# A change to a kernel

A Trainium2 kernel in raw Bass. Each change is traced through the code before it is run; then its result is given, and at the end why.

## The inputs

From the reference program:

~~~python
kernel_name = 'mk_seq_preln_d1_jaxref_r8_dae108'
_drawn_inputs = setup_inputs
def setup_inputs(seed: int=0):
    np.random.seed(seed)
    _w = jnp.asarray
    def _L0_attn_setup():
        import jax, jax.numpy as jnp
        import numpy as np
        HIDDEN = 512
        HEADS = 32
        D_K = HIDDEN // HEADS
        key = jax.random.key(seed)
        ks = jax.random.split(key, 5)
        scale = 1.0 / np.sqrt(HIDDEN)
        x = jax.random.normal(ks[0], (2, 256, HIDDEN), dtype=jnp.float32)
        w_q = jax.random.uniform(ks[1], (HIDDEN, HIDDEN), jnp.float32, -scale, scale)
        w_k = jax.random.uniform(ks[2], (HIDDEN, HIDDEN), jnp.float32, -scale, scale)
        w_v = jax.random.uniform(ks[3], (HIDDEN, HIDDEN), jnp.float32, -scale, scale)
        w_o = jax.random.uniform(ks[4], (HIDDEN, HIDDEN), jnp.float32, -scale, scale)
        return {'x': x, 'w_q': w_q, 'w_k': w_k, 'w_v': w_v, 'w_o': w_o}
    _L0_attn_in = _L0_attn_setup()
    def _L0_ffn_setup():
        import jax, jax.numpy as jnp
        import numpy as np
        H, F, E, K = (512, 800, 8, 2)
        B, S = (1, 64)
        key = jax.random.key(seed)
        k0, k1, k2, k3, k4 = jax.random.split(key, 5)
        x = jax.random.normal(k0, (B, S, H), dtype=jnp.float32)
        gate_w = jax.random.normal(k1, (E, H), dtype=jnp.float32) * 0.02
        w1 = jax.random.normal(k2, (E, F, H), dtype=jnp.float32) * 0.02
        w3 = jax.random.normal(k3, (E, F, H), dtype=jnp.float32) * 0.02
        w2 = jax.random.normal(k4, (E, H, F), dtype=jnp.float32) * 0.02
        return {'x': x, 'gate_w': gate_w, 'w1': w1, 'w2': w2, 'w3': w3}
    _L0_ffn_in = _L0_ffn_setup()
    _d = {'L0_attn_x': _L0_attn_in['x'], 'L0_attn_w_q': _L0_attn_in['w_q'], 'L0_attn_w_k': _L0_attn_in['w_k'], 'L0_attn_w_v': _L0_attn_in['w_v'], 'L0_attn_w_o': _L0_attn_in['w_o'], 'L0_ffn_gate_w': _L0_ffn_in['gate_w'], 'L0_ffn_w1': _L0_ffn_in['w1'], 'L0_ffn_w2': _L0_ffn_in['w2'], 'L0_ffn_w3': _L0_ffn_in['w3']}
    _x0 = _d['L0_attn_x']
    _d['L0_attn_x'] = jax.random.normal(jax.random.fold_in(jax.random.key(seed), 1), (2, 512, 512), dtype=_x0.dtype)
    del _x0
    return _d
def setup_inputs(seed=0):
    import zlib
    import numpy as np
    out = dict(_drawn_inputs(seed))
    spreads = {}
    factors = {'L0_attn_w_q': 5.831,
     'L0_attn_w_k': 4.907,
     'L0_attn_w_v': 3.023,
     'L0_attn_w_o': 3.0,
     'L0_ffn_gate_w': 3.956,
     'L0_ffn_w1': 3.502,
     'L0_ffn_w2': 3.421,
     'L0_ffn_w3': 3.413}
    for name, (base, spread) in spreads.items():
        noise = np.random.default_rng([zlib.crc32(name.encode()), seed]).standard_normal(out[name].shape)
        drawn = base * np.exp(spread * noise) if base else spread * noise
        out[name] = jnp.asarray(drawn.astype(out[name].dtype))
    for name, factor in factors.items():
        out[name] = (out[name] * factor).astype(out[name].dtype)
    return out
~~~

## The kernel

This version passes the check below. Parts that the changes do not touch are left out, as marked.

~~~python
import concourse.bass as bass
from concourse import mybir
from contextlib import ExitStack
P = 128
B, S, HID = 2, 512, 512
NH, D = 32, 16
T = B * S
NT = T // P
TPB = S // P
HC = HID // P
E, F, TOPK = 8, 800, 2
FC = -(-F // P)
# ... lines 13 to 20 left out
BLOCK = 32
RING = 4
SUBS = 3
CAP_0 = 2 * P
CAP = 302
# ... lines 26 to 29 left out
MT = E + EXTRA
THIRDS = sum(c > 2 * P for c in CAPS)
LAST = E - 1
AHEAD = 28
# ... lines 34 to 39 stand in the diff
LOADS = ((0, 2), (2, 4), (4, NU))
W13 = (FC - 1) * UNIT + TUNIT
PARTS = 3
EPS = 1e-5
def moe_layer(nc: bass.Bass, x, wq, wk, wv, wo, gw, w13, w2, w2t, out):
    f32, f32r, bf16 = mybir.dt.float32, mybir.dt.float32r, mybir.dt.bfloat16
    fp16 = mybir.dt.float16
    i32, u32 = mybir.dt.int32, mybir.dt.uint32
    ALU, ACT, AX = mybir.AluOpType, mybir.ActivationFunctionType, mybir.AxisListType
    xn2_dram = nc.dram_tensor("xn2_rows", [1 + T, HID], f32, kind="Internal").ap()
    ctx = ExitStack()
    with ctx:
        def sem(name):
            return ctx.enter_context(nc.semaphore(name))
        def sb(c, name, shape, dt=f32):
            return c.enter_context(nc.sbuf_tensor(name, shape, dt))
        ident = sb(ctx, "ident", [P, P])
# ... lines 57 to 62 left out
        neg_max = sb(ctx, "neg_max", [P, 2, BLOCK], f32r)
        max_rows = sb(ctx, "max_rows", [P, 2, BLOCK], f32r)
# ... lines 65 to 68 left out
        full_at = sb(ctx, "full_at", [P, E, SUBS])
        key_bias = sb(ctx, "key_bias", [P, E])
        cap_bias = sb(ctx, "cap_bias", [P, E])
        row_of = sb(ctx, "row_of", [P, P])
        tokens_0 = sb(ctx, "tokens_0", [P, NT])
        from_row_0 = sb(ctx, "from_row_0", [P, 2], u32)
# ... lines 75 to 80 stand in the diff
        q_lo = sb(proj, "q_lo", [P, NT, S], f32r)
        k_hi = sb(proj, "k_hi", [P, NT, S], f32r)
        k_lo = sb(proj, "k_lo", [P, NT, S], f32r)
# ... lines 84 to 94 left out
        w_hi, w_lo = zip(*((sb(pro, f"w{n}_hi", [P, HC, HID], f32r), sb(pro, f"w{n}_lo", [P, HC, HID], f32r))
# ... lines 96 to 129 left out
        xn2 = sb(ctx, "xn2", [P, NT, HID])
# ... lines 131 to 133 left out
        xg, y_sb = xn2[:, 0:SUBS, :], xn2[:, SUBS:2 * SUBS, :]
        yT = x1[:, :, :].rearrange("p t h -> p (t h)")[:, 0:HC * CAP].rearrange("p (h t) -> p h t", h=HC)
        xgT_hi = sb(ctx, "xgT_hi", [P, HC, CAP], f32r)
        xgT_lo = sb(ctx, "xgT_lo", [P, HC, CAP], f32r)
# ... lines 138 to 142 left out
        second = sb(ctx, "second", [P, NT])
# ... lines 144 to 163 left out
        first = sb(ctx, "first", [P, E])
# ... lines 165 to 181 left out
        weight_of = sb(ctx, "weight_of", [P, TOPK, NT, PARTS, NSUB], bf16)
        w_rest = sb(ctx, "w_rest", [P, 2, TOPK, NT])
        weight_parts = sb(ctx, "weight_parts", [P, PARTS, NSUB])
# ... lines 185 to 194 stand in the diff
        more_i = sb(ctx, "more_i", [P, 1], i32)
        new_f = sb(ctx, "new_f", [P, MT])
        new_i = sb(ctx, "new_i", [P, MT], i32)
        ps4 = ctx.enter_context(nc.psum_tensor("ps4", [P, 4, 512], f32))
        ps2 = ctx.enter_context(nc.psum_tensor("ps2", [P, 2, 512], f32))
        ps_o = ctx.enter_context(nc.psum_tensor("ps_o", [P, 512], f32))
        ps_m = ctx.enter_context(nc.psum_tensor("ps_m", [P, 512], f32))
        banks = [ps4[:, i, :] for i in range(4)] + [ps2[:, i, :] for i in range(2)] + [ps_o[:, :], ps_m[:, :]]
# ... lines 203 to 215 left out
        s_const = sem("s_const")
# ... lines 217 to 239 left out
        s_zero, s_zt = sem("s_zero"), sem("s_zt")
# ... lines 241 to 245 left out
        s_hot, s_inv, s_where = sem("s_hot"), sem("s_inv"), sem("s_where")
# ... lines 247 to 250 left out
        s_w2 = sem("s_w2")
        s_hi13, s_lo13 = sem("s_hi13"), sem("s_lo13")
        s_hi2 = sem("s_hi2")
# ... lines 254 to 259 stand in the diff
        s_down, s_yt, s_yr, s_ye = (sem(n) for n in ("s_down", "s_yt", "s_yr", "s_ye"))
# ... lines 261 to 267 stand in the diff
                jobs += [("t", b, i) for i in range(TPB)]
            jobs += [(kind, b, i) for kind in "qk" for i in range(HC)]
            if b == 0:
# ... lines 271 to 317 left out
        def subs_of(i):
            return -(-cap_of(i) // P)
        def rows_of_sub(i, m):
            return min(P, cap_of(i) - m * P)
        def thirds(i):
            return sum(subs_of(n) == SUBS for n in range(i)) if isinstance(i, int) else THIRDS
        def subs_ahead(i):
            return 2 * i + thirds(i)
        def sub_at(i):
            return SUBS * i if isinstance(i, int) else 2 * (i - E) + MORE_AT
        def by_rows(i):
            return subs_of(i) == 2
        def rows_tiles(i):
            return sum(by_rows(n) for n in range(i)) if isinstance(i, int) else i - THIRDS
        def downs_done(eng, i):
            if not isinstance(i, int) or i and by_rows(i - 1):
                eng.wait_ge(s_last, 2 * rows_tiles(i))
            elif i:
                eng.wait_ge(s_down, HC * thirds(i))
        def y_bank(i, m):
# ... lines 338 to 343 stand in the diff
            return (ps_m[:, :], ps2[:, 0, :], ps2[:, 1, :])[m] if isinstance(i, int) and i == 0 else (
                ps_m[:, :], ps_o[:, :])[m % 2]
        def max_bank(g, what):
# ... lines 347 to 355 left out
        lg_banks = (ps_o[:, :], ps4[:, 2, :], ps4[:, 3, :])
        block = ctx.enter_context(nc.Block())
        @block.sync
        def _(sp):
# ... lines 360 to 365 left out
            sp.dma_start(w_raw[0][:, :, P:HID], wq_c[:, :, P:HID]).then_inc(s_w[0], 16)
# ... lines 367 to 372 left out
            sp.dma_start(xn2_dram[0:1, :], rec_row[0:1, :]).then_inc(s_rows, 16)
# ... lines 374 to 388 left out
            for s in range(-4, NG + 2):
# ... lines 390 to 405 left out
                if 0 <= g < NG:
                    half, c = g % 2, g // 2
# ... lines 408 to 467 left out
            for b in range(B):
                sp.wait_ge(s_xn2, TPB * (b + 1))
                sp.dma_start(xn2_dram[1:1 + T, :].rearrange("(n p) h -> p n h", p=P)[:, b * TPB:(b + 1) * TPB, :],
                             xn2[:, b * TPB:(b + 1) * TPB, :]).then_inc(s_rows, 16)
            for m in range(subs_of(0)):
                sp.wait_ge(s_xg[m], 16)
# ... lines 474 to 482 left out
            for m in range(SUBS):
                sp.wait_ge(s_add[m], 16 * landed(E, m))
        @block.gpsimd
        def _(pool):
            pool.memset(idle_b[:, :], 1.0).then_inc(s_idle, 1)
            pool.memset(ident[:, :], 0.0).then_inc(s_zero, 1)
# ... lines 489 to 492 left out
            pool.affine_select(out=ident[:, :], in_=ident[:, :], compare_op=ALU.not_equal, fill=1.0,
                               base=0, pattern=[[-1, P]], channel_multiplier=1).then_inc(s_const, 1)
            pool.affine_select(out=before_b[:, :], in_=before_b[:, :], compare_op=ALU.is_gt, fill=0.0,
                               base=0, pattern=[[1, P]], channel_multiplier=-1).then_inc(s_const, 1)
            pool.memset(ones_b[:, :], 1.0).then_inc(s_const, 1)
            pool.wait_ge(s_xn, TPB)
            pool.memset(v_ones[:, :, :, :, 1], 1.0).then_inc(s_const, 1)
# ... lines 500 to 502 left out
            pool.iota(e_of[:, :, :], pattern=[[0, NT], [1, E]], base=0, channel_multiplier=0,
                      allow_small_or_imprecise_dtypes=True).then_inc(s_const, 1)
            pool.iota(tile_of[:, :, :], pattern=[[1, E], [0, E]], base=0, channel_multiplier=0,
                      allow_small_or_imprecise_dtypes=True).then_inc(s_const, 1)
            pool.iota(row_of[:, :], pattern=[[1, P]], base=0, channel_multiplier=0,
                      allow_small_or_imprecise_dtypes=True).then_inc(s_const, 1)
            pool.iota(sub_of[:, :], pattern=[[1, NSUB]], base=0, channel_multiplier=0,
                      allow_small_or_imprecise_dtypes=True).then_inc(s_const, 1)
            pool.iota(full_at[:, :, :], pattern=[[0, E], [CAP_MORE, SUBS]], base=0, channel_multiplier=0,
                      allow_small_or_imprecise_dtypes=True).then_inc(s_const, 1)
            pool.iota(key_bias[:, 1:E], pattern=[[-1, E - 1]], base=E - 1, channel_multiplier=0,
                      allow_small_or_imprecise_dtypes=True).then_inc(s_const, 1)
            pool.memset(key_bias[:, 0:1], float(2 * E * T)).then_inc(s_const, 1)
            pool.memset(cap_bias[:, 1:E], float(CAP + STEP)).then_inc(s_const, 1)
            pool.memset(cap_bias[:, 0:1], float(CAP_0)).then_inc(s_const, 1)
            pool.iota(token_parts[:, 0, :, :], pattern=[[0, TOPK], [P, NT]], base=0, channel_multiplier=0,
                      allow_small_or_imprecise_dtypes=True).then_inc(s_const, 1)
            pool.iota(token_parts[:, 1, :, :], pattern=[[0, TOPK], [0, NT]], base=1, channel_multiplier=1,
                      allow_small_or_imprecise_dtypes=True).then_inc(s_const, 1)
            pool.iota(dump_1[:, 0:SUBS * LAST].rearrange("p (t m) -> p t m", m=SUBS), pattern=[[0, LAST], [P, SUBS]],
                      base=T + 1, channel_multiplier=1, allow_small_or_imprecise_dtypes=True).then_inc(s_const, 1)
# ... lines 524 to 531 stand in the diff
            prepare(1)
            pool.wait_ge(s_job, n_of["k", 1, HC - 1] + 1)
            prepare(2)
            pool.wait_ge(s_job, len(jobs))
            prepare(3)
            for c in range(NG // 2 - 1):
# ... lines 538 to 544 left out
                pool.tensor_tensor(o_lo[:, c, :], o_all[:, c, :], o_hi[:, c, :].bitcast(f32),
                                   ALU.subtract).then_inc(s_ol, 1)
                if c == 4:
# ... lines 548 to 550 left out
                    for n in range(HC):
                        pool.wait_ge(s_woh, n + 1)
                        pool.tensor_tensor(wo_lo[:, n, :], wo_sb[:, n, :], wo_hi[:, n, :].bitcast(f32),
                                           ALU.subtract).then_inc(s_wol, 1)
            pool.wait_ge(s_pv, 2 * TPB * NG)
            pool.memset(w2_sb[:, FC - 1, :], 0.0).then_inc(s_tail, 1)
            def gather(at, i):
                for m in range(subs_of(i)):
                    rows = rows_of_sub(i, m)
                    pool.indirect_dma_start(
                        out=xg[0:rows, m, :], out_offset=None, in_=xn2_dram[:, :],
                        in_offset=bass.IndirectOffsetOnAxis(ap=at[0:rows, m:m + 1], axis=0)).then_inc(s_xg[m], 16)
            def rows_in(i, count):
# ... lines 564 to 571 stand in the diff
                pool.wait_ge(s_now, count)
                for m in range(n):
                    rows = rows_of_sub(i, m)
                    pool.wait_ge(s_ye, subs_ahead(i) + m + 1)
                    pool.tensor_tensor(carrier[:, m:m + 1], dump_1[:, 0:1], dump_1[:, 0:1], ALU.add)
                    pool.indirect_dma_start(
                        out=out[:, :], out_offset=bass.IndirectOffsetOnAxis(ap=to_now[0:rows, m:m + 1], axis=0),
                        in_=y_sb[0:rows, m, :], in_offset=None, compute_op=ALU.add).then_inc(s_add[m], 16)
            def added(i):
                for m in range(SUBS):
                    count = landed(i, m)
                    if not (isinstance(count, int) and count == 0):
                        pool.wait_ge(s_add[m], 16 * count)
# ... lines 585 to 609 stand in the diff
            def three(o, x_hi, x_lo, w_hi, w_lo, start, stop):
                pe.matmul(o, x_hi, w_hi, start=start, stop=False)
                pe.matmul(o, x_hi, w_lo, start=False, stop=False)
# ... lines 613 to 635 left out
            def scores(g, u):
# ... lines 637 to 641 left out
                kc, half = divmod(u, 2)
# ... lines 643 to 678 left out
            for n, (kind, b, i) in enumerate(jobs[:-1]):
# ... lines 680 to 693 left out
                else:
                    which = "qkv".index(kind)
                    at = slice(i * P, (i + 1) * P)
                    opening = kind == "q" and (b, i) in ((0, 0), (0, 1), (1, 0))
# ... lines 698 to 771 left out
            def turned(t):
# ... lines 773 to 834 left out
            for t in range(NT):
                last = pe.matmul(ps2[:, 0, 0:E], ones_b[:, :], pk[:, t * E:(t + 1) * E],
# ... lines 837 to 845 left out
            def slots():
                for k in range(TOPK):
                    pe.wait_ge(s_hot, k + 1)
                    for t in range(NT):
# ... lines 850 to 855 stand in the diff
                    for t in range(NT):
                        last = pe.matmul(ps_m[:, 0:PARTS * NSUB], row_hot[:, k, t, :],
# ... lines 858 to 873 stand in the diff
                                                       (w13_hi, xgT_lo, s_xl, s_xl_0)):
                    pe.wait_ge(ready, 1)
                    pe.wait_ge(ready_0, 1)
                    for c in range(HC):
                        if c == HC // 2:
                            pe.wait_ge(ready, subs_of(0))
                        last = pe.matmul(ps4[:, 0, 0:cap], w_part[:, c * P:(c + 1) * P], x_part[:, c, 0:cap],
                                         start=(w_part is w13_hi and x_part is xgT_hi and c == 0),
                                         stop=(x_part is xgT_lo and c == HC - 1))
                return last
            def up(i):
                cap = cap_of(i)
                first = isinstance(i, int) and i == 0
                second = isinstance(i, int) and i == 1
                if not first:
                    pe.wait_ge(s_xl, subs_ahead(i) + subs_of(i))
# ... lines 890 to 895 stand in the diff
                        rows_out(i - 1)
                    pe.wait_ge(s_lo13, NU * i + u + 1)
                    if u == 0 and not first:
# ... lines 899 to 902 left out
                    if u < NU - 1:
                        for half, done in ((0, s_ug), (1, s_up)):
                            if u >= 2:
                                pe.wait_ge((s_silu, s_act)[half], NU * i + u - 1)
                            if first and u == half == 0:
                                last = first_products(cap)
                            for c in range(HC if not first or u or half else 0):
# ... lines 910 to 922 left out
            def rows_out(i):
                pe.wait_ge(s_yt, HC * (thirds(i) + 1))
                for m in range(subs_of(i)):
                    rows = rows_of_sub(i, m)
# ... lines 927 to 930 left out
            def down(i, h):
                first = isinstance(i, int) and i == 0
                if h >= 2:
                    pe.wait_ge(s_yt, HC * thirds(i) + h - 1)
                elif not first:
                    pe.wait_ge(s_ye, subs_ahead(i - 1) + min(h + 2, subs_of(i - 1)))
                cap = cap_of(i)
                for c in range(FC - 1):
                    if h == 0 and c in (0, FC // 2):
                        pe.wait_ge(s_lo2[c // (FC // 2)], i + 1)
# ... lines 941 to 945 left out
                    if h == 1 and c == FC - 3:
# ... lines 947 to 951 left out
            def down_tail(i, h, cap):
                pe.matmul(ps2[:, h % 2, 0:cap], w2_hi[0:STACK, FC - 1, h * P:(h + 1) * P], act_hi[0:STACK, FC - 1, 0:cap],
                          start=False, stop=True).then_inc(s_down, 1)
            def down_rows(i, m):
                n = rows_of_sub(i, m)
                rows = slice(m * P, m * P + n)
                for c in range(FC - 1):
                    if m == 0 and c in (0, FC // 2):
# ... lines 960 to 966 stand in the diff
            def down_rows_tail(i, m):
                n = rows_of_sub(i, m)
                if m == 0:
                    pe.wait_ge(s_al, NU * (i + 1))
                    pe.wait_ge(s_lo2[2], i + 1)
                pe.matmul(y_bank(i, m)[0:n, :], act_hi[0:STACK, FC - 1, m * P:m * P + n], w2_hi[0:STACK, FC - 1, :],
# ... lines 973 to 979 stand in the diff
                    if follows:
                        rows_in(i + 1, 0)
                    down_rows(i, 0)
                    if follows:
                        rows_in(i + 1, 1)
                    down_rows_tail(i, 0)
                    down_rows(i, 1)
# ... lines 987 to 994 stand in the diff
            keep_warm(ps4[:, 1, :], 4)
# ... lines 996 to 1003 stand in the diff
                step(i)
            n = tiles_taken(pe)
            with pe.Fori(E, MT) as i:
                with pe.If(i < n):
                    for m in range(2):
                        rows_in(i, m)
                    step(i)
        @block.scalar
        def _(a):
# ... lines 1013 to 1015 left out
            def weights(which):
                a.wait_ge(s_w[which], 16)
                at = slice(P if which == 0 else 0, HID)
                a.activation(w_hi[which][:, :, at], w_raw[which][:, :, at], ACT.Copy).then_inc(s_wh, 1)
# ... lines 1020 to 1022 left out
            a.activation(w_hi[0][:, :, 0:P], w_raw[0][:, :, 0:P], ACT.Copy).then_inc(s_wqh, 1)
            for n, (kind, b, i) in enumerate(jobs[:-1]):
# ... lines 1025 to 1031 left out
                if kind == "t":
                    a.activation(xnT_hi[:, :, i * P:(i + 1) * P], o.rearrange("p (c t) -> p c t", c=HC),
                                 ACT.Copy).then_inc(s_ja, 1)
                elif kind == "v":
                    a.activation(v_ones[:, b * TPB + i, :, :, 0], o.rearrange("p (h d) -> p h d", d=D),
                                 ACT.Copy).then_inc(s_ja, 1)
                else:
                    hi = q_hi if kind == "q" else k_hi
                    a.activation(hi[:, b * HC + i, :], o, ACT.Copy).then_inc(s_ja, 1)
            def raw_out(g, q0, q1):
# ... lines 1042 to 1045 left out
                a.activation(o_raw[:, g % 2, q0:q1], ps_o[:, q0:q1],
                             ACT.Copy).then_inc(s_or, 2 if q1 - q0 == S else 1)
            whole = [b for at, b in steps if at is None]
            for b in range(TPB * (NG + 1)):
# ... lines 1050 to 1052 left out
                if (s, p) == (0, 1):
                    a.wait_ge(s_job, len(jobs))
                    a.activation(v_ones[:, NT - 1, :, :, 0], ps_o.rearrange("p (h d) -> p h d", d=D),
                                 ACT.Copy).then_inc(s_ja, 1)
                for u in (2 * p, 2 * p + 1):
                    if s < NG:
                        n = s * UNITS + u
                        kc, half = divmod(u, 2)
# ... lines 1061 to 1068 left out
            def turned(t):
# ... lines 1070 to 1075 left out
            def split13(i, u):
                first = isinstance(i, int) and i == 0
# ... lines 1078 to 1083 left out
                else:
                    a.activation(tail_w[:, :, 0, :], w13_sb[:, at].rearrange("p (c n) -> p c n", c=HC),
                                 ACT.Copy).then_inc(s_hi13, 1)
            root(B + 2, 0, 2)
            a.wait_ge(s_on, NG // 2)
            a.activation(o_hi[:, NG // 2 - 1, :], o_all[:, NG // 2 - 1, :], ACT.Copy).then_inc(s_endh, 1)
# ... lines 1090 to 1107 left out
            def split2(i, h):
# ... lines 1109 to 1111 left out
                a.activation(w2_hi[:, c, :], w2_sb[:, c, :], ACT.Copy).then_inc(s_hi2, 1)
            def silu(i, u, cap):
                first = isinstance(i, int) and i == 0
# ... lines 1115 to 1123 left out
                if tail:
                    a.activation(tail_lo[:, 0:cap], ps4[2 * FTAIL:P, 2 * (u % 2), 0:cap], ACT.Copy).then_inc(s_tail_lo, 1)
# ... lines 1126 to 1130 left out
            def inner_hi(i, u, cap):
                a.wait_ge(s_act, NU * i + u + 1)
                downs_done(a, i)
                if u < NU - 1:
                    a.activation(act_hi[:, u, 0:cap], act[:, u % 2, 0:cap], ACT.Copy).then_inc(s_ah, 1)
                else:
                    at = slice(FTAIL, 2 * FTAIL)
# ... lines 1138 to 1150 stand in the diff
                    a.wait_ge(s_init, 16 * (SUBS + 1))
                else:
                    a.wait_ge(s_yr, SUBS * thirds(i))
                cap = cap_of(i)
                a.activation(yT[:, h, 0:cap], ps2[:, h % 2, 0:cap], ACT.Copy).then_inc(s_yt, 1)
            def y_out(i, m):
                if by_rows(i):
                    a.wait_ge(s_last, 2 * rows_tiles(i) + m + 1)
                else:
                    a.wait_ge(s_yr, SUBS * thirds(i) + m + 1)
                a.wait_ge(s_weight, 1)
                free = landed(i, m)
                if not (isinstance(free, int) and free == 0):
                    a.wait_ge(s_add[m], 16 * free)
                rows = rows_of_sub(i, m)
                a.activation(y_sb[0:rows, m, :], y_bank(i, m)[0:rows, :], ACT.Copy,
                             scale=inv[0:rows, 1, bass.ds(sub_at(i) + m, 1)]).then_inc(s_ye, 1)
            def step(i):
                cap = cap_of(i)
                follows = isinstance(i, int) and i < LAST
# ... lines 1171 to 1199 left out
            a.activation(second[:, :], gap[:, :], ACT.Exp).then_inc(s_lex, 1)
            rows_hi(0, 0)
            for half, (ready, done) in enumerate(((s_xt_0, s_xh_0), (s_xt, s_xh))):
                a.wait_ge(ready, half + 1)
                a.activation(xgT_hi[:, 2 * half:2 * half + 2, P:2 * P],
                             ps2[:, half, 0:2 * P].rearrange("p (c t) -> p c t", c=2), ACT.Copy).then_inc(done, 1)
# ... lines 1206 to 1216 left out
        def _(v):
            chain, norms = [0], [0]
            def link(ins):
                chain[0] += 1
                ins.then_inc(s_dve, 1)
                v.wait_ge(s_dve, chain[0])
            def spread(x, t0, t1):
                for t in range(t0, t1):
                    ins = v.bn_stats(stats[:, t, :], x[:, t, :])
                link(ins)
            def variance(t0, t1):
                for t in range(t0, t1):
                    ins = v.bn_aggr(aggr[:, t, :], stats[:, t, :])
                link(ins)
                v.tensor_scalar(rstd[:, t0:t1], aggr[:, t0:t1, 1], EPS, None, ALU.add).then_inc(s_var, 1)
            def scaled(to, x, t0, t1, done):
# ... lines 1233 to 1235 left out
                for t in range(t0, t1):
                    v.tensor_scalar(to[:, t, :], x[:, t, :], aggr[:, t, 0:1], rstd[:, t:t + 1],
                                    ALU.subtract, ALU.mult).then_inc(done, 1)
            def weights(which):
                v.wait_ge(s_wh, which + 1)
                at = slice(P if which == 0 else 0, HID)
                v.tensor_tensor(w_lo[which][:, :, at], w_raw[which][:, :, at], w_hi[which][:, :, at].bitcast(f32),
                                ALU.subtract).then_inc(s_wl, 1)
# ... lines 1244 to 1248 left out
            def maxima_turned(g):
                v.wait_ge(s_mx, 16 * (g + 1))
                if g == 0:
                    v.wait_ge(s_pad, 1)
# ... lines 1253 to 1258 stand in the diff
                if t % 2:
                    link(ins)
                    variance(t - 1, t + 1)
# ... lines 1262 to 1264 left out
            v.tensor_tensor(w_lo[0][:, :, 0:P], w_raw[0][:, :, 0:P], w_hi[0][:, :, 0:P].bitcast(f32),
                            ALU.subtract).then_inc(s_wql, 1)
            for n, (kind, b, i) in enumerate(jobs[:-1]):
# ... lines 1268 to 1275 left out
                if kind == "t":
                    v.wait_ge(s_ja, a_count[n])
                    at = slice(i * P, (i + 1) * P)
                    v.tensor_tensor(xnT_lo[:, :, at], job_bank[n].rearrange("p (c t) -> p c t", c=HC),
                                    xnT_hi[:, :, at].bitcast(f32), ALU.subtract).then_inc(s_jd, 1)
                elif kind in "qk":
                    hi, lo = (q_hi, q_lo) if kind == "q" else (k_hi, k_lo)
                    v.wait_ge(s_ja, a_count[n])
                    v.tensor_tensor(lo[:, b * HC + i, :], job_bank[n], hi[:, b * HC + i, :].bitcast(f32),
                                    ALU.subtract).then_inc(s_jd, 1)
# ... lines 1286 to 1290 left out
            def residual(t):
# ... lines 1292 to 1294 left out
                v.tensor_tensor(x1[:, t, :], o, x1[:, t, :], ALU.add).then_inc(s_res, 1)
# ... lines 1296 to 1360 left out
            for n, (bank, tiles) in enumerate(((0, range(TPB)), (2, range(NT - 1, NT)), (1, range(TPB, NT - 1)))):
                v.wait_ge(s_lg, n + 1)
                lg = lg_banks[bank][:, 0:NT * E].rearrange("p (t e) -> p t e", e=E)
                for t in tiles:
                    ins = v.max(top[:, t, :], lg[:, t, :])
                link(ins)
                for t in tiles:
                    ins = v.max_index(top_i[:, t, :], top[:, t, :], lg[:, t, :])
            link(ins)
            link(v.tensor_copy(top_f[:, :, :], top_i[:, :, :]))
            for k in range(TOPK):
                ins = v.tensor_tensor(pick[:, k, :, :], e_of[:, :, :], wide(top_f[:, :, k]), ALU.is_equal)
# ... lines 1373 to 1412 left out
            for k in range(TOPK):
                ins = v.tensor_tensor(slot_p[:, k, :, :], pick[:, k, :, :], slot_e[:, :, :], ALU.mult)
# ... lines 1415 to 1420 left out
            def experts_of_tiles():
# ... lines 1422 to 1431 left out
                v.tensor_scalar(new_i[:, :], new_f[:, :], 0.0, None, ALU.not_equal).then_inc(s_slot, 1)
            def subs_hot():
                subs = sub_of[:, :].unsqueeze(1).broadcast_to([P, NT, NSUB])
                for k in range(TOPK):
                    ins = v.tensor_tensor(sub_hot[:, k, :, :], subs,
# ... lines 1437 to 1444 left out
            def tables():
                v.wait_ge(s_inv, 1)
                v.tensor_copy(from_row[:, :], ps2[:, 0, 0:NSUB]).then_inc(s_where, 1)
                link(v.tensor_copy(inv[:, 0, :], ps2[:, 0, 0:NSUB]))
                link(v.scalar_tensor_tensor(empty[:, :], inv[:, 0, :], 0.0, dump_1[:, :], ALU.is_equal, ALU.mult))
                v.scalar_tensor_tensor(to_row[:, :], inv[:, 0, :], -1.0, empty[:, :],
                                       ALU.add, ALU.add).then_inc(s_where, 1)
# ... lines 1452 to 1461 left out
            def weights_of(k):
                for n in range(PARTS):
                    ins = v.tensor_tensor(weight_of[:, k, :, n, :], sub_hot[:, k, :, :],
                                          parts[:, n, k, :].unsqueeze(2).broadcast_to([P, NT, NSUB]), ALU.mult)
                ins.then_inc(s_heavy, 1)
            def weights_in():
# ... lines 1468 to 1470 left out
                v.tensor_tensor(inv[:, 1, :], inv[:, 1, :], weight_parts[:, 2, :], ALU.add).then_inc(s_weight, 1)
            def split2(i, h):
                v.wait_ge(s_hi2, 2 * i + h + 1)
                downs_done(v, i)
                c = slice(FC // 2, FC - 1) if h else slice(0, FC // 2)
                v.tensor_tensor(w2_lo[:, c, :], w2_sb[:, c, :], w2_hi[:, c, :].bitcast(f32),
                                ALU.subtract).then_inc(s_lo2[h], 1)
                if h:
                    at = slice(FTAIL, 2 * FTAIL)
                    v.tensor_tensor(w2_hi[at, FC - 1, :], w2_sb[at, FC - 1, :], w2_hi[at, FC - 1, :].bitcast(f32),
                                    ALU.subtract).then_inc(s_lo2[2], 1)
            def rows_lo(i, m):
                v.wait_ge(s_xh, subs_ahead(i) + m + 1)
                if not (isinstance(i, int) and i == 0):
# ... lines 1485 to 1492 stand in the diff
                    v.tensor_tensor(tail_sum[:, 0:cap], ps4[0:2 * FTAIL, 2 * (u % 2), 0:cap], tail_lo[:, 0:cap],
                                    ALU.add).then_inc(s_tail_sum, 1)
                v.wait_ge(s_silu, NU * i + u + 1)
# ... lines 1496 to 1498 left out
                elif not (isinstance(i, int) and i == 0):
# ... lines 1500 to 1504 left out
                else:
                    at = slice(FTAIL, 2 * FTAIL)
                    v.tensor_tensor(act[at, u % 2, 0:cap], gate[at, u % 2, 0:cap], tail_sum[at, 0:cap],
                                    ALU.mult).then_inc(s_act, 1)
            def inner_lo(i, u, cap):
                v.wait_ge(s_ah, NU * i + u + 1)
                downs_done(v, i)
                if u < NU - 1:
                    v.tensor_tensor(act_lo[:, u, 0:cap], act[:, u % 2, 0:cap], act_hi[:, u, 0:cap].bitcast(f32),
                                    ALU.subtract).then_inc(s_al, 1)
                else:
                    at = slice(FTAIL, 2 * FTAIL)
                    v.tensor_tensor(act_hi[2 * FTAIL:STACK, u, 0:cap], act[at, u % 2, 0:cap], act_hi[at, u, 0:cap].bitcast(f32),
                                    ALU.subtract).then_inc(s_al, 1)
            def step(i):
                opening, second = (isinstance(i, int) and i == n for n in range(2))
                cap = cap_of(i)
                for u in range(NU):
# ... lines 1523 to 1525 left out
                    if opening and u <= NU - 3:
                        split13(0, u + 2)
                    if opening and u == 0:
                        rows_of(1)
# ... lines 1530 to 1535 stand in the diff
                    if second and u == 1:
                        weights_of(1)
                    if second and u == 2:
                        weights_in()
                    if u in (3, 4):
# ... lines 1541 to 1547 stand in the diff
                            rows_lo(i + 1, m)
                        for u in (((0, 1), (2, 3), (4, 5, 6)) if i else ((0, 1), (2,), (3, 4, 5, 6)))[m]:
                            split13(i + 1, u)
            v.wait_ge(s_sent, 1)
            subs_hot()
            rows_lo(0, 0)
            for half, (ready, done) in enumerate(((s_xh_0, s_xl_0), (s_xh, s_xl))):
                v.wait_ge(ready, half + 1)
                at = xgT_lo[:, 2 * half:2 * half + 2, P:2 * P]
                v.tensor_tensor(at, ps2[:, half, 0:2 * P].rearrange("p (c t) -> p c t", c=2),
                                xgT_hi[:, 2 * half:2 * half + 2, P:2 * P].bitcast(f32), ALU.subtract).then_inc(done, 1)
# ... lines 1559 to 1572 left out
def kernel(L0_attn_x, L0_attn_w_q, L0_attn_w_k, L0_attn_w_v, L0_attn_w_o,
# ... lines 1574 to 1577 left out
    def rows_first(w_t):
        r, n = w_t.shape
        return np.ascontiguousarray(w_t.reshape(r // P, P, n).transpose(1, 0, 2).reshape(P, -1))
    order = np.array([(8 * c + 4 * half + 2 * p + par) * D + d for c in range(HC)
# ... lines 1582 to 1588 stand in the diff
    w2_t = w2.transpose(0, 2, 1)
    w2_main = np.ascontiguousarray(
        w2_t[:, :main, :].reshape(E, FC - 1, P, HID).transpose(0, 2, 1, 3).reshape(E, P, -1))
    arrays = {
        "x": np.asarray(L0_attn_x).reshape(T, HID),
# ... lines 1594 to 1608 left out
~~~

## The check

Each version is built for the chip and then run in the instruction-level simulator with its race detector on. The run must end, and the outputs must be finite and agree with the reference within bounds. A version can fail by a data race, a semaphore race, a deadlock, NaN or inf, wrong values, a read of memory that it has not written, or a refusal by the build. The simulator fills memory that was never written with NaN and refuses most reads of bytes that still belong to an earlier tile. The race detector takes semaphore waits and drains, with what follows from them, as order. Queue order serves between TensorE's matmuls and transposes, except in the row-tile case below; on another engine it does not order a compute instruction's write after an earlier compute instruction's read, whatever the distance. It also counts as data races, when nothing orders them, two engines on one PSUM bank and 32-partition quadrant, reads included; two matmuls from different row tiles of one tiling mode into one bank and quadrant; and two Pool instructions in which different Q7 cores both read or both write the same 16 partitions, the cores being counted from each operand's start partition. A wait on an engine's compute instruction covers its earlier compute instructions. Most reads of SBUF or PSUM bytes last written under another tensor's name are refused, padding included.

## Change 1, to the kernel above

~~~diff
--- before.py
+++ after.py
@@ -34,6 +34,8 @@
 FILL = {57: (0, 0, 2), 58: (0, 2, 3), 59: (0, 3, 4), 60: (1, 0, 1), 61: (1, 1, 2), 62: (1, 2, 3), 63: (1, 3, 4)}
 MORE_AT = SUBS * LAST + 2
 NSUB = MORE_AT + 2 * EXTRA
+PIECED = 2
+PIECED_AT = SUBS * PIECED
 UNIT = 2 * HC * P
 TUNIT = 2 * HC * FTAIL
 NU = FC
@@ -75,6 +77,8 @@
         token_parts = sb(ctx, "token_parts", [P, 2, TOPK, NT])
         dump_1 = sb(ctx, "dump_1", [P, NSUB])
         gw_pad = sb(ctx, "gw_pad", [P, HC, 32])
+        spread_4 = sb(ctx, "spread_4", [P, P // BLOCK, P // BLOCK, BLOCK])
+        piece_of = sb(ctx, "piece_of", [P, 1])
         chunk_sum = sb(ctx, "chunk_sum", [P, E])
         proj = ExitStack()
         q_hi = sb(proj, "q_hi", [P, NT, S], f32r)
@@ -185,10 +189,11 @@
         inv = sb(ctx, "inv", [P, 2, NSUB])
         empty = sb(ctx, "empty", [P, NSUB])
         from_row = sb(ctx, "from_row", [P, NSUB], u32)
+        from_piece = sb(ctx, "from_piece", [P, P // BLOCK, MORE_AT - PIECED_AT], u32)
         to_row = sb(ctx, "to_row", [P, NSUB], u32)
         from_now = sb(ctx, "from_now", [P, SUBS], u32)
         to_now = sb(ctx, "to_now", [P, SUBS], u32)
-        carrier = sb(ctx, "carrier", [P, SUBS + 1])
+        carrier = sb(ctx, "carrier", [P, SUBS + E])
         passed = sb(ctx, "passed", [P, E, E])
         tile_f = sb(ctx, "tile_f", [P, MT])
         tile_i = sb(ctx, "tile_i", [P, MT], i32)
@@ -254,6 +259,8 @@
         s_lo2 = [sem(f"s_lo2_{h}") for h in range(3)]
         s_xg = [sem(f"s_xg{m}") for m in range(SUBS)]
         s_xt, s_xh, s_xl = (sem(n) for n in ("s_xt", "s_xh", "s_xl"))
+        s_piece = [sem(f"s_piece{m}") for m in range(SUBS)]
+        s_list, s_from, s_xd = sem("s_list"), sem("s_from"), sem("s_xd")
         s_ug, s_up, s_silu, s_act = (sem(n) for n in ("s_ug", "s_up", "s_silu", "s_act"))
         s_ah, s_al = (sem(n) for n in ("s_ah", "s_al"))
         s_tail_lo, s_tail_sum = sem("s_tail_lo"), sem("s_tail_sum")
@@ -261,7 +268,7 @@
         s_last = sem("s_last")
         s_add = [sem(f"s_add{m}") for m in range(SUBS)]
         s_now, s_sent = sem("s_now"), sem("s_sent")
-        N_CONST = 18
+        N_CONST = 19
         jobs = []
         for b in range(B):
             if b == 0:
@@ -338,6 +345,28 @@
             return ps2[:, m, :] if by_rows(i) else (ps_o[:, :], ps2[:, 0, :], ps2[:, 1, :])[m]
         def landed(i, m):
             return i if m < 2 else thirds(i)
+        def pieced(i):
+            return isinstance(i, int) and i >= PIECED
+        def blocks_of(i, m):
+            return -(-rows_of_sub(i, m) // BLOCK)
+        def pieces_ahead(i, m):
+            return sum(blocks_of(n, m) for n in range(PIECED, i) if m < subs_of(n))
+        def subs_pieced(i):
+            return subs_ahead(i) - subs_ahead(PIECED)
+        def subs_turned(i):
+            return subs_ahead(i) if isinstance(i, int) else subs_ahead(i) - subs_pieced(E)
+        def whole_rows(i, m):
+            return landed(i, m) if isinstance(i, int) else i - (E - PIECED)
+        def turned_home(i, m):
+            n = blocks_of(i, m) * P
+            home = xn2[:, 2 * SUBS + m, 0:n] if m < 2 else xg[:, m, HID - n:HID]
+            return home.rearrange("p (c t) -> p c t", c=HC)
+        def turned_rows(i, m):
+            if pieced(i):
+                turned = turned_home(i, m)
+            else:
+                turned = rows_bank(i, m).rearrange("p (c t) -> p c t", c=HC)
+            return turned[:, :, 0:rows_of_sub(i, m)]
         def unit_at(u):
             return u * UNIT, UNIT if u < NU - 1 else TUNIT
         def rows_bank(i, m):
@@ -524,8 +553,12 @@
             pool.iota(dump_1[:, SUBS * LAST:NSUB].rearrange("p (t m) -> p t m", m=2), pattern=[[0, EXTRA + 1], [P, 2]],
                       base=T + 1, channel_multiplier=1, allow_small_or_imprecise_dtypes=True).then_inc(s_const, 1)
             pool.memset(gw_pad[:, :, :], 0.0).then_inc(s_gz, 1)
+            pool.memset(spread_4[:, :, :, :], 0.0).then_inc(s_zt, 1)
             pool.memset(e_before[:, :, :], 1.0).then_inc(s_zt, 1)
-            pool.wait_ge(s_zt, 1)
+            pool.wait_ge(s_zt, 2)
+            pool.affine_select(out=spread_4[:, :, :, :], in_=spread_4[:, :, :, :], compare_op=ALU.not_equal,
+                               fill=float(P // BLOCK), base=0, pattern=[[-BLOCK, P // BLOCK], [0, P // BLOCK], [-1, BLOCK]],
+                               channel_multiplier=1).then_inc(s_const, 1)
             pool.affine_select(out=e_before[:, :, :], in_=e_before[:, :, :], compare_op=ALU.is_gt, fill=0.0,
                                base=0, pattern=[[1, E], [-1, E]], channel_multiplier=0).then_inc(s_const, 1)
             pool.wait_ge(s_job, n_of["q", 1, HC - 1] + 1)
@@ -564,8 +597,17 @@
                 n = subs_of(i)
                 pool.tensor_copy(from_now[:, 0:n], from_row[:, bass.ds(sub_at(i), n)]).then_inc(s_now, 1)
                 pool.wait_ge(s_now, count)
-                pool.tensor_tensor(carrier[:, SUBS:], dump_1[:, 0:1], dump_1[:, 0:1], ALU.add)
+                pool.tensor_tensor(carrier[:, SUBS:SUBS + 1], dump_1[:, 0:1], dump_1[:, 0:1], ALU.add)
                 gather(from_now, i)
+            def pieces_in(i):
+                pool.tensor_tensor(carrier[:, SUBS + i:SUBS + i + 1], dump_1[:, 0:1], dump_1[:, 0:1], ALU.add)
+                for m in range(subs_of(i)):
+                    for g in range(blocks_of(i, m)):
+                        at = sub_at(i) + m - PIECED_AT
+                        pool.indirect_dma_start(
+                            out=xg[:, m, g * P:(g + 1) * P], out_offset=None,
+                            in_=xn2_dram[:, :].rearrange("r (a k) -> (r a) k", a=P // BLOCK),
+                            in_offset=bass.IndirectOffsetOnAxis(ap=from_piece[:, g, at:at + 1], axis=0)).then_inc(s_piece[m], 16)
             def add_rows(i, count):
                 n = subs_of(i)
                 pool.tensor_copy(to_now[:, 0:n], to_row[:, bass.ds(sub_at(i), n)]).then_inc(s_now, 1)
@@ -585,25 +627,29 @@
             pool.wait_ge(s_where, 1)
             pool.wait_ge(s_rows, 16 * (1 + B))
             gather(from_row_0, 0)
-            pool.tensor_tensor(carrier[:, SUBS:], dump_1[:, 0:1], dump_1[:, 0:1], ALU.add).then_inc(s_sent, 1)
+            pool.tensor_tensor(carrier[:, SUBS:SUBS + 1], dump_1[:, 0:1], dump_1[:, 0:1], ALU.add).then_inc(s_sent, 1)
             pool.wait_ge(s_where, 2)
             pool.wait_ge(s_xt, subs_ahead(1))
             rows_in(1, 1)
             for i in range(E):
                 if i < E - 2:
-                    pool.wait_ge(s_xt, subs_ahead(i + 2))
-                    rows_in(i + 2, 2 * i + 2)
+                    if i == 0:
+                        pool.wait_ge(s_from, 1)
+                        pool.wait_ge(s_xt, subs_ahead(2))
+                    else:
+                        pool.wait_ge(s_xd, subs_pieced(i + 2))
+                    pieces_in(i + 2)
                 if i == 0:
                     pool.wait_ge(s_where, 3)
                     pool.wait_ge(s_init, 16 * (SUBS + 1))
                 added(i)
-                add_rows(i, 2 * i + 3 if i < E - 2 else E + i)
+                add_rows(i, i + 2)
             n = tiles_taken(pool)
             with pool.Fori(E, MT) as i:
                 with pool.If(i < n):
-                    rows_in(i, 2 * i)
+                    rows_in(i, 2 * i - (E - 2))
                     added(i)
-                    add_rows(i, 2 * i + 1)
+                    add_rows(i, 2 * i - (E - 3))
                     added(i + 1)
         @block.tensor
         def _(pe):
@@ -850,6 +896,13 @@
                         last = pe.matmul(ps2[:, 0, 0:NSUB], row_hot[:, k, t, :], token_of[:, k, t, :],
                                          start=(k == 0 and t == 0), stop=(k == TOPK - 1 and t == NT - 1))
                 last.then_inc(s_inv, 1)
+            def pieces_listed():
+                pe.wait_ge(s_where, 3)
+                n = MORE_AT - PIECED_AT
+                for g in range(P // BLOCK):
+                    last = pe.matmul(ps_o[:, g * n:(g + 1) * n], spread_4[:, g, :, :].rearrange("p a j -> p (a j)"),
+                                     inv[:, 0, PIECED_AT:MORE_AT], start=True, stop=True)
+                last.then_inc(s_list, 1)
             def slot_weights():
                 for k in range(TOPK):
                     pe.wait_ge(s_heavy, k + 1)
@@ -858,16 +911,19 @@
                                          weight_of[:, k, t, :, :].rearrange("p a m -> p (a m)"),
                                          start=(k == 0 and t == 0), stop=(k == TOPK - 1 and t == NT - 1))
                 last.then_inc(s_invw, 1)
+            def chunk_in(m, rows, c):
+                return xg[0:rows, m, :].rearrange("r (p c) -> r c p", c=HC)[:, c, :]
             def rows_in(i, m):
                 rows = rows_of_sub(i, m)
-                pe.wait_ge(s_xg[m], 16 * (landed(i, m) + 1))
+                pe.wait_ge(s_xg[m], 16 * (whole_rows(i, m) + 1))
+                if isinstance(i, int) and i == m == 1:
+                    pe.wait_ge(s_from, 1)
                 if not isinstance(i, int):
                     pe.wait_ge(s_ye, subs_ahead(i))
                 if not (isinstance(i, int) and i == 0):
                     pe.wait_ge(s_xl, subs_ahead(i) + max(m - 1, 0))
                 for c in range(HC):
-                    last = pe.transpose(rows_bank(i, m)[:, c * P:c * P + rows], xg[0:rows, m, c * P:(c + 1) * P],
-                                        ident[0:rows, 0:rows])
+                    last = pe.transpose(rows_bank(i, m)[:, c * P:c * P + rows], chunk_in(m, rows, c), ident[0:rows, 0:rows])
                 last.then_inc(s_xt, 1)
             def first_products(cap):
                 for w_part, x_part, ready, ready_0 in ((w13_hi, xgT_hi, s_xh, s_xh_0), (w13_lo, xgT_hi, s_xh, s_xh_0),
@@ -890,6 +946,8 @@
                 for u in range(NU):
                     if u == 2 and first:
                         slots()
+                    if u == 4 and first:
+                        pieces_listed()
                     if u == 3 and second:
                         slot_weights()
                     if u == 1 and isinstance(i, int) and not first and not by_rows(i - 1):
@@ -960,7 +1018,7 @@
                         pe.wait_ge(s_lo2[c // (FC // 2)], i + 1)
                     if m == 0:
                         pe.wait_ge(s_al, NU * i + c + 1)
-                    if m == 1 and c == FC // 2 and isinstance(i, int) and i < LAST and subs_of(i + 1) == SUBS:
+                    if m == 1 and c == FC // 2 and isinstance(i, int) and i == 0:
                         rows_in(i + 1, 2)
                     three(y_bank(i, m)[0:n, :], act_hi[:, c, rows], act_lo[:, c, rows], w2_hi[:, c, :],
                           w2_lo[:, c, :], c == 0, False)
@@ -973,7 +1031,7 @@
                           start=False, stop=True).then_inc(s_last, 1)
             def step(i):
                 up(i)
-                follows = isinstance(i, int) and i < LAST
+                follows = isinstance(i, int) and i + 1 < PIECED
                 if by_rows(i):
                     if not (isinstance(i, int) and i == 0):
                         pe.wait_ge(s_ye, subs_ahead(i))
@@ -987,8 +1045,6 @@
                     down_rows_tail(i, 1)
                 else:
                     for h in range(HC):
-                        if h < subs_of(i + 1):
-                            rows_in(i + 1, h)
                         down(i, h)
             pe.wait_ge(s_sorted, 1)
             rows_in(0, 0)
@@ -996,8 +1052,7 @@
             pe.wait_ge(s_xg[1], 16)
             for half, done in enumerate((s_xt_0, s_xt)):
                 for c in range(2):
-                    at = slice((2 * half + c) * P, (2 * half + c + 1) * P)
-                    last = pe.transpose(ps2[:, half, c * P:(c + 1) * P], xg[:, 1, at], ident[:, :])
+                    last = pe.transpose(ps2[:, half, c * P:(c + 1) * P], chunk_in(1, P, 2 * half + c), ident[:, :])
                 last.then_inc(done, 1)
             keep_warm(ps4[:, 1, :], 6)
             for i in range(E):
@@ -1138,13 +1193,14 @@
                     a.activation(act_hi[0:FTAIL, u, 0:cap], act[at, u % 2, 0:cap], ACT.Copy)
                     a.activation(act_hi[at, u, 0:cap], act[at, u % 2, 0:cap], ACT.Copy).then_inc(s_ah, 1)
             def rows_hi(i, m):
-                a.wait_ge(s_xt, subs_ahead(i) + m + 1)
+                if pieced(i):
+                    a.wait_ge(s_xd, subs_pieced(i) + m + 1)
+                else:
+                    a.wait_ge(s_xt, subs_turned(i) + m + 1)
                 if not (isinstance(i, int) and i == 0):
                     a.wait_ge(s_up, NU * i)
                 rows = rows_of_sub(i, m)
-                a.activation(xgT_hi[:, :, m * P:m * P + rows],
-                             rows_bank(i, m).rearrange("p (c t) -> p c t", c=HC)[:, :, 0:rows],
-                             ACT.Copy).then_inc(s_xh, 1)
+                a.activation(xgT_hi[:, :, m * P:m * P + rows], turned_rows(i, m), ACT.Copy).then_inc(s_xh, 1)
             def hidden_out(i, h):
                 a.wait_ge(s_down, HC * thirds(i) + h + 1)
                 if thirds(i) == 0:
@@ -1253,6 +1309,9 @@
                 if g >= 2:
                     v.wait_ge(s_row[(g - 2) % 4], 64 * ((g - 2) // 4 + 1))
                 v.transpose(max_rows[:, g % 2, :].bitcast(f32), neg_max[:, g % 2, :].bitcast(f32)).then_inc(s_mt, 1)
+            for a in range(P // BLOCK):
+                ins = v.memset(piece_of[BLOCK * a:BLOCK * (a + 1), :], float(a))
+            link(ins)
             for t, done in enumerate((s_x[0], *s_x_more)):
                 v.wait_ge(done, 16)
                 ins = v.bn_stats(stats[:, t, :], x_sb[:, t, :])
@@ -1485,8 +1544,18 @@
                     v.wait_ge(s_up, NU * i)
                 rows = rows_of_sub(i, m)
                 at = slice(m * P, m * P + rows)
-                v.tensor_tensor(xgT_lo[:, :, at], rows_bank(i, m).rearrange("p (c t) -> p c t", c=HC)[:, :, 0:rows],
-                                xgT_hi[:, :, at].bitcast(f32), ALU.subtract).then_inc(s_xl, 1)
+                v.tensor_tensor(xgT_lo[:, :, at], turned_rows(i, m), xgT_hi[:, :, at].bitcast(f32),
+                                ALU.subtract).then_inc(s_xl, 1)
+            def pieces_from():
+                v.wait_ge(s_list, 1)
+                n = MORE_AT - PIECED_AT
+                v.tensor_scalar(from_piece[:, :, :], ps_o[:, 0:P // BLOCK * n].rearrange("p (g n) -> p g n", n=n),
+                                piece_of[:, 0:1], None, ALU.add).then_inc(s_from, 1)
+            def pieces_turned(i, m):
+                n = blocks_of(i, m)
+                v.wait_ge(s_piece[m], 16 * (pieces_ahead(i, m) + n))
+                v.transpose(turned_home(i, m).rearrange("p c (g k) -> p g c k", k=BLOCK),
+                            xg[:, m, 0:n * P].rearrange("p (g k c) -> p g c k", k=BLOCK, c=HC)).then_inc(s_xd, 1)
             def gated(i, u, cap):
                 if u == NU - 1:
                     v.wait_ge(s_tail_lo, i + 1)
@@ -1530,6 +1599,8 @@
                     if opening and u == 1:
                         tables()
                         experts_of_tiles()
+                    if opening and u == NU - 2:
+                        pieces_from()
                     if second and u == 0:
                         token_weights()
                         weights_of(0)
@@ -1541,7 +1612,14 @@
                         split2(i, u - 3)
                     if u == NU - 2:
                         inner_lo(i, u, cap)
+                    if isinstance(i, int) and 2 <= i < LAST and u in (1, 2):
+                        for m in ((0, 2), (1,))[u - 1]:
+                            if m < subs_of(i + 1):
+                                pieces_turned(i + 1, m)
                 inner_lo(i, NU - 1, cap)
+                if second:
+                    for m in range(subs_of(2)):
+                        pieces_turned(2, m)
                 if isinstance(i, int) and i < LAST:
                     for m in range(SUBS):
                         if m < subs_of(i + 1):
@@ -1582,7 +1660,7 @@
                       for par in range(2) for d in range(D) for half in range(2) for p in range(2)])
     w1, w2, w3 = (np.asarray(w) for w in (L0_ffn_w1, L0_ffn_w2, L0_ffn_w3))
     main = (FC - 1) * P
-    gate_w, up_w = (w.transpose(0, 2, 1).reshape(E, HC, P, F).transpose(0, 2, 1, 3) for w in (w1, w3))
+    gate_w, up_w = (w.transpose(0, 2, 1).reshape(E, P, HC, F) for w in (w1, w3))
     pairs = np.stack([w[..., :main].reshape(E, P, HC, FC - 1, P).transpose(0, 1, 3, 2, 4) for w in (gate_w, up_w)], axis=3)
     tails = np.concatenate([w[..., main:] for w in (gate_w, up_w)], axis=3)
     w13 = np.ascontiguousarray(np.concatenate([pairs.reshape(E, P, -1), tails.reshape(E, P, -1)], axis=2))
~~~

### Trace

1. Hunks in order.
 - Constants: PIECED=2, PIECED_AT=6. MORE_AT=3*7+2=23, so the list has 17 columns.
 - New SBUF: `spread_4` [P,4,4,32] (2 KiB), `piece_of` [P,1], `from_piece` [P,4,17] u32; `carrier` grows from 4 to 11 columns.
 - Semaphores `s_piece`, `s_list`, `s_from`, `s_xd`; N_CONST becomes 19.
 - Helpers `pieced`, `blocks_of`, `pieces_ahead`, `subs_pieced`, `subs_turned`, `whole_rows`, `turned_home`, `turned_rows`.
 - Pool: `spread_4` memset and select; `pieces_in`; new `s_now` counts; new waits.
 - PE: `pieces_listed` into `ps_o`; `chunk_in` strided columns; experts 2 to 7 lose their PE transposes.
 - ACT: `rows_hi` waits. DVE: `piece_of`, `pieces_from`, `pieces_turned`.
 - Host: gate and up weights use hidden index p*4+c.

2. Layout. `chunk_in` reads `xg[0:rows, m, :]` as `(p c)`, column c, so partition p of chunk c holds h=4p+c. The host reshape (E, P, HC, F) gives w[p, c]=w[4p+c]. These agree. `pairs` still reshapes from (E,P,HC,...), and `tails` concatenates on axis 3, so the shapes match. w2 does not touch the input hidden index.

3. Piece rows. `xn2_dram` viewed as `(r a) k` has 4 pieces of 128 floats per row. Piece a of row r is row 4r+a and covers h=128a..128a+127. The destination is partition q, columns g*128.., and the piece is from token 32g+j. With q=32a+j, `xg[q, g*128+4k+c]` = x[token 32g+j, 128a+4k+c]. The 32x32 block transpose over (j,k) puts the value at partition 32a+k, column j. There h=128a+4k+c=4(32a+k)+c, so p=32a+k. This matches step 2.

4. Index matrix. `spread_4` is indexed [x, g, a, j], with affine value x-32g-j. It is 4.0 where x=32g+j. The matmul output at partition 32a+j is the sum over x of spread*inv = 4*inv[32g+j, col]. `inv[:,0]` holds row number 0..1024, times 4 plus a; `xn2_dram` has 1+T rows, so the maximum is 4*1024+3=4099 of 4100. `piece_of` is a per quadrant. The fp32 matmul has one non-zero term, an integer up to 1024 times 4. Empty slots give row 0, which is already written by `xn2_dram[0:1]`. The indices are right.

5. `inv[:,0,:]` is written by a `link`ed copy before `s_where` reaches 2; PE waits `s_where` 3. Who makes 3? Pool also waits for 3 in unchanged code, so a third increment exists in the omitted tail of `tables` or `experts_of_tiles`. DVE's `tables()` runs at u==1 of expert 0 and PE asks at u==4, so no cycle arises if PE supplies the needed products before then; `slots()` is at u==2. Does `weights_in` write `inv[:,1,:]` only? Yes, separate columns.

6. `ps_o` use: 4*17=68 columns. Each matmul has start=True in one bank on disjoint columns, each group one matmul, so clearing bits costs nothing. Who else uses `ps_o` then? `y_bank(0, m)` is (ps_m, ps2 0, ps2 1) or, through the changed line, for by_rows expert 0 some bank. CAP_0=256 so subs_of(0)=2. The printed code has `return ps2[:, m, :] if by_rows(i)`, hence ps2 for row tiles. `rows_bank(i,m)` for i=0 is (ps_m, ps2 0, ps2 1)[m], otherwise (ps_m, ps_o)[m%2]. So `rows_in(1,1)` transposes to `ps_o` during down of expert 0, and the diff adds `if i == m == 1: pe.wait_ge(s_from, 1)`, which orders it after `pieces_from`. Earlier `ps_o` use was logits bank 0, read by `v.max`, whose `link` precedes everything feeding `s_where`. That closes.

7. Could that wait lock? `pieces_from` is at DVE expert 0, u==5 (NU=7), after gated(0,5)-like work. It waits `s_list`, raised by PE at the start of u==4. PE reaches u=4 after silu/act of u=1 and `s_lo13` 4, given at DVE u=1 by split13(0,3). PE's `s_where` 3 is at DVE u=1. No cycle. PE's down_rows(0,0) precedes `rows_in(1,1)`, and DVE at u=5 waits on nothing from down(0).

8. `rows_in(1,2)` for three sub-tiles of expert 1: CAP=302, rows 46, bank `ps_m`, guarded by `s_xl >= subs_ahead(1)+1`=3. DVE needs rows_lo(1,0) after `s_up`7; unchanged order. For i≥2, `follows` is false (i+1<2), so only expert 0 follows. Expert 1's `down` has no rows_in.

9. Pool expert counts. `s_now`: rows_in(1,1) takes 1. At i=0, pieces_in does not touch it, and add_rows(0,2) gives 2. At i=7, add_rows gives 9. Loop i=8: rows_in(8, 2*8-6=10) and add_rows(8, 2*8-5=11). Next 12 and 13. Consistent.

10. Gather of expert 2: waits `s_from` 1 and `s_xt >= subs_ahead(2)`. Total: expert 0 gives 2, expert 1 gives thirds, 3; subs_ahead(2)=4+thirds(2)=5. PE transposes have read `xg` for expert 1. Gathers need no `s_where` beyond `s_from`, which implies it. `from_piece` is a direct DMA index written once, with `s_from` covering it.
 The destination is full `xg[:, m, g*P:(g+1)*P]`, blocks 4,4,2 for 128,128,34 rows. When m=2: blocks_of=2, columns 0..255 of `xg[:,2,:]`.
 The home for m=2 is `xg[:,2,512-256:512]`, columns 256..511: disjoint from the source.

11. Homes for m<2: `xn2[:, 6+m, :]`. `xg` is xn2 slots 0..2 and `y_sb` 3..5; NT=8, so slots 6 and 7 are free once xn2 was sent. Its last readers are the sync DMA to `xn2_dram` (s_rows 48) and the logits path. `s_piece` comes after Pool's `pool.wait_ge(s_rows, ...)`, so the home write follows the DMA read. PE transposes of xn2 for routing precede `s_sorted` through logits. Closed. Are all 128 partitions of the home written? The transpose covers n*... for all partitions, yes.

12. Slots m≥2 tails: rows 34 of 64 for expert 2. Token slots beyond the capacity, 34..63 of expert 2's sub 2, are gathered by columns j in `inv` computed for all 128 rows. Could a list entry there be beyond range? It is still a matmul result from one-hots, 0 or a row number, finite; `turned_rows` cuts to 34.

13. Home reuse. pieces_turned(i+1) at DVE step i, u=1,2 writes homes while readers of expert i's home are rows_hi(i) and rows_lo(i). DVE rows_lo waits `s_xh >= subs_ahead(i)+m+1`, so ACT's reads are covered when DVE issues rows_lo of that m. DVE's own read by rows_lo(i,m) before write by transpose in step i: same-engine write after earlier read needs a wait. `s_xl` is not waited by DVE directly, but PE's up(i) waits `s_xl >= subs_ahead(i)+subs_of(i)`, its products raise `s_ug`/`s_up`, and ACT's silu raises `s_silu`; DVE waits `v.wait_ge(s_silu, NU*i+u+1)` in gated. By u==1 this has transitively covered rows_lo(i). Good. For i=1, second: the home is first used at the end of step 1.

14. pieces_turned source `xg` versus next gather: Pool waits `s_xd >= subs_pieced(i+2)`. At i=1: subs_pieced(3)=subs_ahead(3)-5=9-6... recompute: if every expert from 1 has three subs, subs_ahead(2)=4+1=5, subs_ahead(3)=6+2=8, difference 3. So expert 2 was turned. For m=2, the home in `xg[:,2,256:512]` is not the gather's destination for g<2. Good: a gather of expert 3 (columns 0..127) misses expert 2's home.

15. What of CAPS with other sizes, for example a sub 2 larger than 64 rows? CAP=302 gives 46; CAP_MORE is for extra tiles, unpieced. The CAPS list is left out; smaller capacities shrink blocks. If some expert has 2 subs, the semaphores per m use `pieces_ahead(i, m)` with the m<subs_of filter, consistent.

16. `s_piece` counts: each DMA +16, and the wait is for all blocks issued: 16*(ahead+n). Is a later expert's gather in flight at that time? It waits `s_xd`, after the turn. The wait can be met only by the full set.

17. Order of `s_xd`: DVE turns m=0,2 at u=1, then 1 at u=2 from expert 3 on; expert 2 goes 0,1,2. rows_hi(i,m) waits `s_xd >= subs_pieced(i)+m+1`. For m=1 with order 0,2,1 the count 2 means sub 2, not 1. When does ACT run rows_hi(3,1)? At the end of ACT's step 2, and it also waits `s_up >= NU*i`=21. PE's last up of expert 2 (u=6) needs... `s_up` 21 includes the tail of expert 2, dependent on act waits `u>=2: s_act NU*i+u-1`. For u=5 PE waits `s_act` 14+4=18, i.e. gated(2,3) done, which DVE issues after u=2's turns. `s_up` NU*3 thus implies the turns were issued; a wait on DVE's gated(2,3) covers its earlier instructions. Ordered. DVE's own rows_lo(3,m) waits `s_xh`, hence the same.

18. ACT rows_hi waits `s_up >= NU*i` where i is the new expert: 7*3=21, as used. For expert 2: end of step 1, DVE turns 0,1,2 in order, `s_xd` 1,2,3. Fine. A semaphore race would need unordered increments against a wait; all are on DVE in queue order.

19. Deadlock for DVE step 1's end: it waits `s_piece` of expert 2, gathered after `s_xt`≥5, PE's rows_in(1,2) at down of expert 0. rows_in(1,2) needs `s_xl` 3 and `s_xg[2]` 16 only: whole_rows(1,2)=thirds(1)=0, and rows_in(1,1) on Pool sends it. Pool issues pieces_in(2) before added(0). No cycle. Later Pool pieces_in(i+2) precedes added(i), add_rows(i), whose `s_ye` depends on down(i); `s_xd` for i+1's data was taken in step i, before. At Pool i=1 it waits `s_xd`≥3, from DVE end of step 1, which follows inner_lo(1,6), then add_rows(1). Does inner_lo(1) need Pool add of 1? downs_done(1) needs PE down(0) only. y_out(1) needs `s_add` of landed(1)=1, add_rows(0), issued earlier. No cycle.

20. Extras: whole_rows(i,m)=i-6, for i=8: 2, waits 48. `s_xg[0]` got experts 0,1 =32, then tile 8 =48. Good. subs_turned(8)=subs_ahead(8)-subs_pieced(8)=subs_ahead(2)=5, +m+1. Good; for later i it adds 2 each. The Pool gather for tile 8 overwrites `xg[:,0..1]` after Pool's add_rows(7), whose `s_ye` means expert 7's downs, well past the turns. Queue-wise `s_xd` is implied. Extras' whole-row gather writes only m<2; the m=2 home is untouched.

21. Engine legality. `v.transpose` with 4-D access: output `p c (g k)->p g c k`, both [128, n, 4, 32]; the source is strided by 4 elements. A DVE block transpose on multi-dimensional patterns takes 32-column blocks in stream order; innermost 32, so each (g,c) is one block. Source at k index of token column? `"p (g k c) -> p g c k"` gives k = hidden offset, partition j = token. Output k runs over tokens in `(g k)`. Correct. The Trainium skill does not state a dimension limit for this transpose; for m<2 g=4: dims are partition plus three free, which the 4-D layout holds.

22. f32 data into f32r? `turned_home` is f32, read by copies. Shapes match: turned_rows [128,4,rows]. Space: about 2.3 KiB added plus; the total cannot be formed from the printed lines. `piece_of` memset at partition starts 0,32,64,96 is legal, and `link` covers all four. The name `a` in the vector block is local. N_CONST: one more s_const. `s_zt` becomes 2; both memsets increment it, and other waits on `s_zt` are not printed. `spread_4` readers follow s_const waits in PE.

23. Pool `carrier` cells: columns 3+i, for i=2..7: 5..10, size 11. Distinct columns avoid unordered write-write, while rows_in in the loop reuses column 3, written at rows_in(1) and s_sent; the old code also did this many times. Pool-core partition conflicts are not changed, since operands start at partition 0.

24. `down(i,h)` in ps2 for expert 1 waits `s_ye` of expert 0. The removed rows_in also carried `s_xl`/`s_xg` waits, `s_xl` protecting `ps_m`/`ps_o`. slot_weights writes `ps_m` at expert 1, u==3: earlier users rows_bank(1,0) and (1,2) are read by rows_lo before `s_xl` 5, which up(1) waits. For rows_out into `ps_o`, m=0 of expert i≥1, the guard on the previous y_out(i-1) read has to be found. y_bank for thirds is (ps_o, ps2 0, ps2 1), so `ps_o` is written by rows_out(i) and read by ACT y_out(i,0); next rows_out(i+1) comes a full expert later, after down(i+1,h<2) waited `s_ye >= subs_ahead(i)+min(h+2, 3)`, covering y_out(i,0). Closed.

25. Weighing: indices, layouts, counts and reuse orders all close. The riskiest access is the out-of-order turn 0,2,1 against rows_hi's count, closed by `a.wait_ge(s_up, NU * i)`. Residual risks are the strided 4-D transpose and unseen space. The forecast is a pass.

Verdict before the run: it passes the check (chance of passing: 75 in 100).

### Result

The version passed the check. It also gave the right result on a Trainium2 chip.

## Why change 1 passed

A near version failed with a semaphore race:

~~~text
SemaphoreRace: PE (I-1612) waits for semaphore $126 s_const >= 1, which can be met by DVE (I-7659) (incremented it to 1) and also by Pool (I-1054) (incremented it to 5), Pool (I-1057) (incremented it to 6), Pool (I-1058) (incremented it to 7): on hardware the wait may pass after either.
~~~

From that version to this one:

~~~diff
--- before.py
+++ after.py
@@ -269,5 +269,5 @@
         s_add = [sem(f"s_add{m}") for m in range(SUBS)]
         s_now, s_sent = sem("s_now"), sem("s_sent")
-        N_CONST = 19 + P // BLOCK
+        N_CONST = 19
         jobs = []
         for b in range(B):
@@ -1311,5 +1311,6 @@
                 v.transpose(max_rows[:, g % 2, :].bitcast(f32), neg_max[:, g % 2, :].bitcast(f32)).then_inc(s_mt, 1)
             for a in range(P // BLOCK):
-                v.memset(piece_of[BLOCK * a:BLOCK * (a + 1), :], float(a)).then_inc(s_const, 1)
+                ins = v.memset(piece_of[BLOCK * a:BLOCK * (a + 1), :], float(a))
+            link(ins)
             for t, done in enumerate((s_x[0], *s_x_more)):
                 v.wait_ge(done, 16)
~~~

The easiest place to break was the completion signal of the four `piece_of` memsets. They sit near the start of the Vector queue, while Pool counts its own constants on `s_const`, beginning with the `affine_select` that makes `ident`.

The near version ended each memset with `.then_inc(s_const, 1)` and raised `N_CONST` by `P // BLOCK` = 4. The total was right, but low counts lost their meaning. The message shows PE's wait `s_const >= 1` met by a DVE increment, with Pool's increments landing at 5, 6 and 7. Four DVE increments came first in that run, so the first Pool one reached 5. The wait could therefore pass before `ident` was built. That the Pool instruction reaching 5 is the `ident` select is likely, from queue order; the message does not name the buffer.

This version ends the loop with `link(ins)`, which raises and waits on `s_dve`. The wait on the last memset covers the earlier ones. The only reader of `piece_of`, `pieces_from`, is on the same engine and comes later, so no other engine needs the signal. `N_CONST = 19` then counts the one new increment, Pool's select of `spread_4`.

The deciding rule comes from the message: a wait must not be one that another engine's increment can also meet, when that increment is ordered neither after the wait nor after the increments that the wait counted. The check's rule that a wait on an engine's compute instruction covers its earlier compute instructions closes the memsets.

The trace in hindsight. The forecast was right. Step 22 decided the point that the near version broke: "`link` covers all four", with one more `s_const`. It never asked whether low `s_const` waits still meant Pool's work, and step 25 named the turn order 0, 2, 1 as the riskiest access instead. Step 5 is false in its account of `s_where`, though its conclusion holds: in `tables` the `from_row` copy raises it before the `link`ed `inv` copy, and the printed `to_row` instruction after that raises it again. Pool already waits for 1 before `s_sent`, which Vector awaits before expert 0, so these two are 2 and 3; the increment in left-out lines is the first, and the `inv` copy falls between 2 and 3. The wait for 3 therefore covers `inv`. Step 6 first gives `y_bank(0, m)` the tuple that belongs to `rows_bank`, then reads `ps2` correctly. Recounted: `from_piece` has 17 columns, the highest piece index is 4099 of 4100 rows, `s_act` is 14+4=18, the first extra tile waits 48, and `pieces_in` uses columns 5 to 10 of the 11 of `carrier`. Steps 15, 22 and 24 leaned on left-out lines. The result settles the doubts on the strided 4-D transpose, on space and on other `s_zt` waits; the chip run agrees with the values.

To carry over. When a change adds a constant made by a second engine, check every low-count wait on the shared constant semaphore, not only the total, since an increment from the new engine can meet a wait meant for the first engine's work. If the constant's only reader is on the engine that writes it, that engine's own chain semaphore is enough.
